# A change to a kernel

A Trainium2 kernel in raw Bass. Each change is traced through the code before it is run; then its result is given, and at the end why.

## The inputs

From the reference program:

~~~python
kernel_name = 'mk_adj_resnorm_d1_adj_r2_fb550d'
_drawn_inputs = setup_inputs
def setup_inputs(seed: int=0):
    np.random.seed(seed)
    _w = jnp.asarray
    def _rec_inputs():
        import jax
        import jax.numpy as jnp
        _gk = jax.random.key(seed)
        x = 7.22e-05 + 1 * jax.random.normal(jax.random.fold_in(_gk, 1), (2048, 512), jnp.float32)
        _w = (1.0 + jnp.arange(2048, dtype=jnp.float32)) ** (-0.5)
        _w = _w / _w.mean()
        _pij = jnp.clip(0.000976562 * _w[:, None] * _w[None, :], 0.0, 1.0)
        _a = jax.random.uniform(jax.random.fold_in(_gk, 2), (2048, 2048)) < _pij
        _a = jnp.logical_or(_a, jnp.swapaxes(_a, -1, -2))
        _a = jnp.logical_or(_a, jnp.eye(2048, dtype=bool))
        _af = _a.astype(jnp.float32)
        _d = jnp.maximum(_af.sum(-1), 1.0) ** (-0.5)
        _af = _af * _d[..., :, None] * _d[..., None, :]
        adj = _af
        return (x, adj)
    x, adj = _rec_inputs()
    def _L0_gnn_setup():
        import jax, jax.numpy as jnp
        import numpy as np
        N = 4096
        D = 512
        def adjacent_mat(adj):
            adj = adj + jnp.eye(adj.shape[0], dtype=adj.dtype)
            deg = jnp.sum(adj, axis=1)
            dinv = jnp.where(deg > 0, deg ** (-0.5), 0.0).astype(adj.dtype)
            return dinv[:, None] * adj * dinv[None, :]
        key = jax.random.key(seed)
        k1, k2 = jax.random.split(key)
        x = jax.random.normal(k1, (N, D), dtype=jnp.float32)
        Coefficient2 = 1e-08 * jnp.ones((N, N), dtype=jnp.float32)
        A = jax.random.uniform(k2, (N, N), dtype=jnp.float32)
        return {'x': x, 'Coefficient2': Coefficient2, 'A': A}
    _L0_gnn_all = _L0_gnn_setup()
    _L0_gnn_in = {k: v for k, v in _L0_gnn_all.items() if k in ()}
    del _L0_gnn_all
    return {'x': x, 'adj': adj}
def setup_inputs(seed=0):
    import zlib
    import numpy as np
    out = dict(_drawn_inputs(seed))
    spreads = {}
    factors = {}
    for name, (base, spread) in spreads.items():
        noise = np.random.default_rng([zlib.crc32(name.encode()), seed]).standard_normal(out[name].shape)
        drawn = base * np.exp(spread * noise) if base else spread * noise
        out[name] = jnp.asarray(drawn.astype(out[name].dtype))
    for name, factor in factors.items():
        out[name] = (out[name] * factor).astype(out[name].dtype)
    return out
~~~

## The kernel

This version passes the check below. Lines that stand in the diff are not repeated here, as marked.

~~~python
def build(nc, x, adj, out):
    from contextlib import ExitStack
    import concourse.bass as bass
    from concourse import mybir
    F32, F32R, BF16 = mybir.dt.float32, mybir.dt.float32r, mybir.dt.bfloat16
    ALU = mybir.AluOpType
    ACT = mybir.ActivationFunctionType
    AX = mybir.AxisListType
    P = 128
    N, D = x.shape
    NB = N // P
    G = 4
    NR = NB - G
    CB = 4
# ... lines 15 to 20 stand in the diff
    a_rows = adj.rearrange("(b p) n -> b p n", p=P)
    a_cols = adj.rearrange("(k p) (m c) -> m p k c", p=P, c=P)
    x_rows = x.rearrange("(b p) d -> b p d", p=P)
    out_rows = out.rearrange("(b p) d -> b p d", p=P)
    at_scratch = nc.dram_tensor("at_scratch", [NR, P, NB, P], F32).ap()
    ctx = ExitStack()
    with ctx:
        place = [16640]
        def at(name, shape, dt, offset):
            return nc.alloc_sbuf_tensor_at(name, shape, dt, offset=offset)
        def sb(name, shape, dt):
            size = F
            for n in shape[1:]:
                size *= n
            offset = place[0]
            place[0] += -(-size // 32) * 32
            return at(name, shape, dt, offset), offset
        def sem(name):
            return ctx.enter_context(nc.semaphore(name))
        u_hi, _ = sb("u_hi", [P, NB, D], F32R)
        u_lo, u_lo_at = sb("u_lo", [P, NB, D], F32R)
        x_in = at("x_in", [P, NB, D], F32, u_lo_at)
        z_hi, z_hi_at = sb("z_hi", [P, NB, D], F32R)
        z_lo, z_lo_at = sb("z_lo", [P, NB, D], F32R)
        w0_hi = at("w0_hi", [P, LOTS, G, P], F32R, z_hi_at)
        w0_lo = at("w0_lo", [P, LOTS, G, P], F32R, z_lo_at)
# ... lines 47 to 53 stand in the diff
        col_acc, col_acc_at = sb("col_acc", [P, NB, P], F32)
        x_res = at("x_res", [P, 2, D], F32, col_acc_at)
        y_out = at("y_out", [P, 2, D], F32, col_acc_at + 2 * D * F)
        ident, _ = sb("ident", [P, P], F32)
# ... lines 58 to 64 stand in the diff
        deg_pow, _ = sb("deg_pow", [P, NB], F32)
        dinv, _ = sb("dinv", [P, NB], F32)
        dinv_half, _ = sb("dinv_half", [P, NB], F32)
        stats, _ = sb("stats", [P, 2, 6], F32)
        mean_var, _ = sb("mean_var", [P, 2, 2], F32)
        var_eps, _ = sb("var_eps", [P, 2], F32)
# ... lines 71 to 83 stand in the diff
        s_hi0 = sem("g0_hi_ready")
# ... lines 85 to 92 stand in the diff
        s_pow = sem("deg_pow_made")
        s_dinv = sem("dinv_made")
        s_dhalf = sem("dinv_half_made")
        s_uh = sem("u_hi_ready")
        s_ul = sem("u_lo_ready")
        s_prod = sem("g0_step_done")
        s_row = [sem(f"row_loaded{s}") for s in range(2)]
        s_col = [sem(f"col_loaded{s}") for s in range(2)]
        s_stored = [sem(f"at_stored{s}") for s in range(2)]
        s_row2 = [sem(f"row_loaded_again{s}") for s in range(2)]
        s_at = [sem(f"at_reloaded{s}") for s in range(2)]
        s_xres = [sem(f"xres_loaded{s}") for s in range(2)]
        s_out = [sem(f"out_stored{s}") for s in range(2)]
        s_tr = sem("transposed")
        s_evac = sem("at_copied")
        s_diag = sem("diag_added")
        s_w = sem("w_summed")
        s_hi = sem("hi_ready")
        s_lo = sem("lo_ready")
        s_mm = sem("panel_done")
        s_zh = sem("z_hi_ready")
        s_zl = sem("z_lo_ready")
        s_res = sem("residual_added")
        s_stat = sem("stats_made")
        s_var = sem("var_made")
        s_veps = sem("var_eps_made")
        s_rstd = sem("rstd_made")
        s_y = sem("y_normalised")
        block = ctx.enter_context(nc.Block())
        def piece(t, k, b0, b1):
            slot, shift = k % DEPTH, 0
            if k >= NB - DEPTH:
                slot, shift = 2 + k % 2, k - DEPTH * ((k - NB + DEPTH) // 2)
            of = ((rows, cols), (rows_x, cols_x))[slot // 2][t]
            return of[:, slot % 2, b0 - shift:b1 - shift, :]
        def chunks_of(k):
            return [(b, min(b + CB, NB)) for b in range(k, NB, CB)]
        def mirrored(k):
            return NR <= k < NB - 1
        def chunk_at(k):
# ... lines 133 to 177 stand in the diff
                row_slot_free(p, NR // 2 - 1, j)
                sp.dma_start(rows[:, j].rearrange("p b c -> p (b c)"), a_rows[NR + j]).then_inc(s_row2[j], 16)
                sp.dma_start(x_res[:, j], x_rows[NR + j]).then_inc(s_xres[j], 16)
            for j in range(2):
                sp.wait_ge(s_lo, NC * (NR - 2 + j) + NC)
                sp.dma_start(cols[:, j], at_scratch[j]).then_inc(s_at[j], 16)
            def load_x(s, q, j):
                sp.wait_ge(s_res, s - 1)
                sp.dma_start(x_res[:, j], x_rows[q]).then_inc(s_xres[j], 16)
            def store(s, q, j):
                sp.wait_ge(s_y, s + 1)
                sp.dma_start(out_rows[q], y_out[:, j]).then_inc(s_out[j], 16)
            for s in range(2, G):
                sp.wait_ge(s_tr, NC * (NR + s - 1))
                sp.dma_start(rows[:, s % 2].rearrange("p b c -> p (b c)"), a_rows[NR + s]).then_inc(s_row2[s % 2], 16)
                load_x(s, NR + s, s % 2)
                store(s - 2, NR + s - 2, s % 2)
            for j in range(2):
                load_x(G + j, j, j)
                store(G - 2 + j, NB - 2 + j, j)
                sp.wait_ge(s_lo, NC * (NR + G + j) + NC)
                sp.dma_start(cols[:, j], at_scratch[2 + j]).then_inc(s_at[j], 16)
            with sp.Fori(1, NR // 2 - 1) as i:
                for j in range(2):
                    q = 2 * i + j
                    load_x(G + q, q, j)
                    store(G + q - 2, q - 2, j)
                    sp.wait_ge(s_lo, NC * (NB + q) + NC)
                    sp.dma_start(cols[:, j], at_scratch[q + 2]).then_inc(s_at[j], 16)
            for j in range(2):
                load_x(NB - 2 + j, NR - 2 + j, j)
                store(NB - 4 + j, NR - 4 + j, j)
            for j in range(2):
                store(NB - 2 + j, NR - 2 + j, j)
            for j in range(2):
                sp.wait_ge(s_out[j], 16 * (NB // 2))
        @block.gpsimd
        def _(pool):
            nc.gpsimd.memset(ones[:], 1.0).then_inc(s_const, 1)
            nc.gpsimd.memset(ident[:], 0.0).then_inc(s_const, 1)
            nc.gpsimd.memset(ident2[:], 0.0).then_inc(s_const, 1)
            nc.gpsimd.memset(mhalf[:], -0.5).then_inc(s_const, 1)
            nc.gpsimd.memset(col_acc[:], 0.0).then_inc(s_const, 1)
            pool.wait_ge(s_const, 5)
            for t, v in ((ident, 1.0), (ident2, 2.0)):
                nc.gpsimd.affine_select(out=t[:], in_=t[:], compare_op=ALU.not_equal, fill=v, base=0,
                                        pattern=[[-1, P]], channel_multiplier=1).then_inc(s_ident, 1)
            def invert_root(k):
                pool.wait_ge(s_safe, k + 1)
                nc.gpsimd.tensor_tensor(deg_pow[:, k:k + 1], deg_safe[:, k:k + 1], mhalf[:],
                                        ALU.pow).then_inc(s_pow, 1)
                pool.wait_ge(s_pow, k + 1)
# ... lines 230 to 244 stand in the diff
            with pool.Fori(0, NB // 2) as i:
                for j in range(2):
                    rstd_of(2 * i + j, j)
        @block.tensor
        def _(pe):
            def passes(out_, hi, lo, mov_hi, mov_lo, first, last):
                nc.tensor.matmul(out_, hi, mov_hi, start=first, stop=False)
                nc.tensor.matmul(out_, hi, mov_lo, start=False, stop=False)
                return nc.tensor.matmul(out_, lo, mov_hi, start=False, stop=last)
            def transposes(bank, src, s):
# ... lines 255 to 317 stand in the diff
                    if k // CB not in seen:
                        seen.add(k // CB)
                        pe.wait_ge(s_lo, NC * g + k // CB + 1)
                    between(n)
                    last = passes(acc[j], w_hi[:, j, k], w_lo[:, j, k], mov_hi[:, k], mov_lo[:, k],
                                  n == 0, n == NB - 1)
                last.then_inc(s_mm, 1)
# ... lines 325 to 337 stand in the diff
                if NC * q + c < 2:
                    pe.wait_ge(s_evac, NC * NR)
                else:
                    pe.wait_ge(s_lo, NC * (NR + q) + c - 1)
                transposes(c % 2, rows[:, q % 2, CB * c:CB * c + CB], s_tr)
            def ahead2(q):
                return lambda k: chunk2(q, AHEAD[k]) if k in AHEAD and q < G else None
            pe.wait_ge(s_zl, G + NR - 2)
            multiply(NR - 1, 1, u_hi, u_lo, ahead2(0))
            def z_last(n):
                if n == NB - 1:
                    pe.wait_ge(s_zl, NB)
                ahead2(1)(n)
            pe.wait_ge(s_zl, NB - 1)
            multiply(NR, 0, z_hi, z_lo, z_last, [k for k in range(NB) if k != NR - 1] + [NR - 1])
            for s in range(1, G):
                if s >= 2:
                    pe.wait_ge(s_res, s - 1)
                multiply(NR + s, s % 2, z_hi, z_lo, ahead2(s + 1))
            with pe.Fori(0, NR // 2) as i:
                for j in range(2):
                    s = G + 2 * i + j
                    pe.wait_ge(s_res, s - 1)
# ... lines 361 to 390 stand in the diff
            def high1(p, j, c):
                act.wait_ge(s_w, NC * p + c + 1)
                nc.scalar.activation(w_hi[:, j, CB * c:CB * c + CB], cols[:, j, CB * c:CB * c + CB],
                                     ACT.Copy).then_inc(s_hi, 1)
            def z_high(m, src):
                nc.scalar.activation(z_hi[:, m], src, ACT.Copy, scale=dinv_half[:, bass.ds(m, 1)]).then_inc(s_zh, 1)
            def panel1(p, j, mm):
                copy_at(p, j, 0)
                copy_at(p, j, 1)
                if mm is not None:
                    act.wait_ge(s_mm, mm)
                high1(p, j, 0)
                copy_at(p, j, 2)
                high1(p, j, 1)
# ... lines 405 to 422 stand in the diff
            def high2(q, c):
                act.wait_ge(s_tr, NC * (NR + q) + c + 1)
                nc.scalar.activation(w_hi[:, q % 2, CB * c:CB * c + CB], tp[c % 2], ACT.Copy).then_inc(s_hi, 1)
            def high3(q, i, j):
                act.wait_ge(s_at[j], 16 * i + 16)
                act.wait_ge(s_mm, NR + q - 1)
                for c in range(NC):
                    nc.scalar.activation(w_hi[:, j, CB * c:CB * c + CB], cols[:, j, CB * c:CB * c + CB],
                                         ACT.Copy).then_inc(s_hi, 1)
            for q in range(G):
                act.wait_ge(s_mm, NR + q - 1)
                for c in range(NC):
                    high2(q, c)
                if q == 0:
                    act.wait_ge(s_mm, NR)
                    z_high(NR - 1, acc[1])
            with act.Fori(0, (NB - G) // 2) as i:
                for j in range(2):
                    high3(G + 2 * i + j, i, j)
        @block.vector
        def _(dve):
            dve.wait_ge(s_ident, 2)
# ... lines 445 to 457 stand in the diff
                                        ALU.max).then_inc(s_safe, 1)
                nc.vector.tensor_scalar(deg_pos[:, k:k + 1], deg[:, k:k + 1], -one, None, ALU.is_gt).then_inc(s_pos, 1)
            def u_low(k):
# ... lines 461 to 498 stand in the diff
                    add(cols[:, j, CB * c:CB * c + CB], rows[:, j, CB * c:CB * c + CB],
                        cols[:, j, CB * c:CB * c + CB], s_w)
                dve.wait_ge(s_col[j], 16 * i + 16)
                add(cols[:, j, p], cols[:, j, p], ident2[:], s_diag)
                dve.wait_ge(s_diag, p + 1)
                sum_chunk(0)
                for c in range(1, NC):
                    sum_chunk(c)
                    low(p, j, c - 1, cols[:, j, CB * (c - 1):CB * c])
                low(p, j, NC - 1, cols[:, j, CB * (NC - 1):NB])
            def z_low(n, m, src):
# ... lines 510 to 524 stand in the diff
                    low(NR + q, q % 2, c, tp[c % 2])
            def low3(q, j):
                for c in range(NC):
                    low(NR + q, j, c, cols[:, j, CB * c:CB * c + CB])
            def finish(q, i, j, again):
                dve.wait_ge(s_xres[j], 16 * i + 16)
                if again:
                    dve.wait_ge(s_out[j], 16 * i)
                dve.wait_ge(s_mm, NR + q + 1)
                add(y_out[:, j], acc[j], x_res[:, j], s_res)
                dve.wait_ge(s_res, q + 1)
                nc.vector.bn_stats(stats[:, j], y_out[:, j]).then_inc(s_stat, 1)
                dve.wait_ge(s_ident, 2)
                dve.wait_ge(s_stat, q + 1)
                nc.vector.bn_aggr(mean_var[:, j], stats[:, j]).then_inc(s_var, 1)
                dve.wait_ge(s_var, q + 1)
                nc.vector.tensor_scalar(var_eps[:, j:j + 1], mean_var[:, j, 1:2], EPS, None, ALU.add).then_inc(s_veps, 1)
                dve.wait_ge(s_rstd, q + 1)
                nc.vector.tensor_scalar(y_out[:, j], y_out[:, j], mean_var[:, j, 0:1], rstd[:, j:j + 1],
                                        ALU.subtract, ALU.mult).then_inc(s_y, 1)
            low2(0)
            z_low(NB - 1, NR - 1, acc[1])
            for q in range(G):
                if q < G - 1:
                    low2(q + 1)
                else:
                    low3(q + 1, 0)
                finish(q, q // 2, q % 2, q >= 2)
            with dve.Fori(0, (NB - G) // 2 - 1) as i:
                for j in range(2):
                    q = G + 2 * i + j
                    low3(q + 1, 1 - j)
                    finish(q, G // 2 + i, j, True)
            low3(NB - 1, 1)
            finish(NB - 2, NB // 2 - 1, 0, True)
            finish(NB - 1, NB // 2 - 1, 1, True)
def kernel(x, adj):
    import numpy as np
    import concourse.bacc as bacc
    from concourse import mybir
    from concourse.bass_utils import run_bass_kernel_spmd
    nc = bacc.Bacc("TRN2", target_bir_lowering=False, num_devices=1)
    arrays = {"x": np.ascontiguousarray(x), "adj": np.ascontiguousarray(adj)}
    aps = [nc.dram_tensor(n, a.shape, mybir.dt.float32, kind="ExternalInput").ap() for n, a in arrays.items()]
    out = nc.dram_tensor("out", arrays["x"].shape, mybir.dt.float32, kind="ExternalOutput").ap()
    build(nc, *aps, out)
    return run_bass_kernel_spmd(nc, [arrays], core_ids=[0]).results[0]["out"]
~~~

## The check

Each version is built for the chip and then run in the instruction-level simulator with its race detector on. The run must end, and the outputs must be finite and agree with the reference within bounds. A version can fail by a data race, a semaphore race, a deadlock, NaN or inf, wrong values, a read of memory that it has not written, or a refusal by the build. The simulator fills memory that was never written with NaN and refuses most reads of bytes that still belong to an earlier tile.

## Change 1, to the kernel above

~~~diff
--- before.py
+++ after.py
@@ -15,6 +15,9 @@
     NC = NB // CB
     DEPTH = 4
     LOTS = 8
+    CLOSE = 6
+    STORE_FIRST_AFTER = 11
+    FIRST_SUM, FIRST_HIGH, FIRST_LOW = {0: (0, 1), 1: (2, 3)}, {0: (0,), 1: (1, 2), 2: (3,)}, {1: (1,), 2: (2, 3)}
     EPS = 1e-5
     TINY = 1e-30
     F = 4
@@ -47,7 +50,8 @@
         rows_x = at("rows_x", [P, DEPTH - 2, NB, P], F32, z_hi_at + LOTS * G * P * F)
         cols_x = at("cols_x", [P, DEPTH - 2, NB, P], F32, z_lo_at + LOTS * G * P * F)
         w_hi, w_hi_at = sb("w_hi", [P, 2, NB, P], F32R)
-        w_lo, _ = sb("w_lo", [P, 2, NB, P], F32R)
+        w_lo, w_lo_at = sb("w_lo", [P, 2, NB, P], F32R)
+        at_first = at("at_first", [P, NB, P], F32, w_lo_at + NB * P * F)
         junk = at("junk", [P, 2, NB, P], BF16, w_hi_at + NB * P * F)
         rows, _ = sb("rows", [P, 2, NB, P], F32)
         cols, _ = sb("cols", [P, 2, NB, P], F32)
@@ -58,7 +62,8 @@
         ident2, _ = sb("ident2", [P, P], F32)
         ones, _ = sb("ones", [P, 1], F32)
         mhalf, _ = sb("mhalf", [P, 1], F32)
-        row_sum, _ = sb("row_sum", [P, NB], F32)
+        row_sum, _ = sb("row_sum", [P, 2, NB], F32)
+        deg_part, _ = sb("deg_part", [P, NB], F32)
         deg, _ = sb("deg", [P, NB], F32)
         deg_pos, _ = sb("deg_pos", [P, NB], F32)
         deg_safe, _ = sb("deg_safe", [P, NB], F32)
@@ -71,13 +76,15 @@
         rstd, _ = sb("rstd", [P, 2], F32)
         ps = ctx.enter_context(nc.psum_tensor("ps", [P, 8, CB * P], F32))
         acc0 = [ps[:, m] for m in range(G)]
-        tp = [ps[:, n].rearrange("p (b c) -> p b c", c=P) for n in (G, G + 1, G + 3)]
+        tp = [ps[:, n].rearrange("p (b c) -> p b c", c=P) for n in (G, G + 1)]
         csum = ps[:, G + 2]
         acc = [ps[:, G + 3], ps[:, G + 2]]
         s_const = sem("constants_made")
         s_ident = sem("ident_made")
         s_rx = [sem(f"row_and_x_loaded{s}") for s in range(4)]
         s_c = [sem(f"col_part_loaded{s}") for s in range(4)]
+        s_r0 = [sem(f"row0_half_loaded{h}") for h in range(2)]
+        s_c0 = [sem(f"col0_half_loaded{h}") for h in range(2)]
         s_t0 = sem("g0_transposed")
         s_diag0 = sem("g0_diag_added")
         s_add0 = sem("g0_chunk_added")
@@ -85,8 +92,11 @@
         s_lo0 = sem("g0_lo_ready")
         s_hiw = sem("g0_mirror_hi_ready")
         s_rsum = sem("row_summed")
+        s_cnext = sem("col_acc_next_made")
+        s_cmid = sem("col_acc_near_made")
         s_cacc = sem("col_acc_made")
         s_ones = sem("col_sum_in_psum")
+        s_dpart = sem("deg_part_made")
         s_deg = sem("deg_made")
         s_safe = sem("deg_safe_made")
         s_pos = sem("deg_pos_made")
@@ -133,45 +143,73 @@
             return sum(len(chunks_of(j)) + mirrored(j) for j in range(k))
         def chunk_end(k):
             return chunk_at(k) + len(chunks_of(k))
+        def row_x_count(k):
+            return 32 * (k // 4) + (32 if k % 4 else 16)
+        def col_count(k):
+            return 16 * (k // 4) + (16 if k % 4 else 0)
+        def pieces_of(k):
+            cs = chunks_of(k)
+            if len(cs) == 1:
+                return [(k, NB, chunk_end(k))]
+            first = (len(cs) + 1) // 2
+            return [(k, cs[first - 1][1], chunk_at(k) + first), (cs[first][0], NB, chunk_end(k))]
+        def pieces_end(k):
+            return sum(len(pieces_of(j)) for j in range(k + 1))
+        HALF = NB // 2
         @block.sync
         def _(sp):
+            def load_first():
+                for h in range(2):
+                    sp.dma_start(rows[:, 0, HALF * h:HALF * h + HALF].rearrange("p b c -> p (b c)"),
+                                 a_rows[0, :, HALF * h * P:(HALF * h + HALF) * P]).then_inc(s_r0[h], 16)
+                for h in range(2):
+                    b = max(1, HALF * h)
+                    sp.dma_start(piece(1, 0, b, HALF * h + HALF), a_cols[0, :, b:HALF * h + HALF]).then_inc(s_c0[h], 16)
+                sp.dma_start(x_in[:, 0], x_rows[0]).then_inc(s_rx[0], 16)
             def load_step(k):
                 if k >= DEPTH:
                     sp.wait_ge(s_t0, chunk_end(k - DEPTH))
                 if DEPTH <= k < NB - DEPTH:
-                    sp.wait_ge(s_rsum, k - DEPTH + 1)
+                    sp.wait_ge(s_rsum, pieces_end(k - DEPTH))
                     sp.wait_ge(s_cacc, k - DEPTH + 1)
                     sp.wait_ge(s_lo0, k - DEPTH + 1)
                 sp.dma_start(piece(0, k, k, NB).rearrange("p b c -> p (b c)"),
                              a_rows[k, :, k * P:N]).then_inc(s_rx[k % 4], 16)
+                if k == DEPTH:
+                    sp.wait_ge(s_lo, NC)
                 if k < NB - 1:
                     sp.dma_start(piece(1, k, k + 1, NB), a_cols[k, :, k + 1:NB]).then_inc(s_c[k % 4], 16)
                 sp.dma_start(x_in[:, k], x_rows[k]).then_inc(s_rx[k % 4], 16)
-            for k in range(NB):
+            load_first()
+            for k in range(1, NB):
                 load_step(k)
-            for j in range(2):
+                if k == STORE_FIRST_AFTER:
+                    sp.wait_ge(s_evac, NC)
+                    sp.dma_start(at_scratch[0], at_first[:]).then_inc(s_stored[0], 16)
+            for j in (1, 0):
                 k = NB - 2 * DEPTH + j
                 sp.wait_ge(s_t0, chunk_end(k))
-                sp.wait_ge(s_rsum, k + 1)
+                sp.wait_ge(s_rsum, pieces_end(k))
                 sp.wait_ge(s_cacc, k + 1)
                 sp.wait_ge(s_lo0, k + 1)
-                sp.dma_start(rows[:, j].rearrange("p b c -> p (b c)"), a_rows[j]).then_inc(s_row[j], 16)
-                sp.dma_start(cols[:, j], a_cols[j]).then_inc(s_col[j], 16)
+                sp.dma_start(rows[:, j].rearrange("p b c -> p (b c)"), a_rows[2 - j]).then_inc(s_row[j], 16)
+                sp.dma_start(cols[:, j], a_cols[2 - j]).then_inc(s_col[j], 16)
             def store_at(p, j):
                 sp.wait_ge(s_evac, NC * p + NC)
                 sp.dma_start(at_scratch[p], rows[:, j]).then_inc(s_stored[j], 16)
             def row_slot_free(p, i, j):
                 sp.wait_ge(s_stored[j], 16 * i + 16)
                 sp.wait_ge(s_w, NC * p + NC)
-            with sp.Fori(0, NR // 2 - 1) as i:
+            def turn(p, i, j):
+                store_at(p, j)
+                row_slot_free(p, i, j)
+                sp.dma_start(rows[:, j].rearrange("p b c -> p (b c)"), a_rows[p + 2]).then_inc(s_row[j], 16)
+                sp.wait_ge(s_lo, NC * p + NC)
+                sp.dma_start(cols[:, j], a_cols[p + 2]).then_inc(s_col[j], 16)
+            turn(1, 0, 1)
+            with sp.Fori(1, NR // 2 - 1) as i:
                 for j in range(2):
-                    p = 2 * i + j
-                    store_at(p, j)
-                    row_slot_free(p, i, j)
-                    sp.dma_start(rows[:, j].rearrange("p b c -> p (b c)"),
-                                 a_rows[p + 2]).then_inc(s_row[j], 16)
-                    sp.wait_ge(s_lo, NC * p + NC)
-                    sp.dma_start(cols[:, j], a_cols[p + 2]).then_inc(s_col[j], 16)
+                    turn(2 * i + j, i, j)
             for j in range(2):
                 p = NR - 2 + j
                 store_at(p, j)
@@ -230,15 +268,23 @@
                 pool.wait_ge(s_pos, k + 1)
                 nc.gpsimd.tensor_tensor(dinv[:, k:k + 1], deg_pow[:, k:k + 1], deg_pos[:, k:k + 1],
                                         ALU.mult).then_inc(s_dinv, 1)
-            for k in range(NB + 1):
-                if k >= 1:
-                    invert_root(k - 1)
+            def accumulate(k, b0, b1, chunks, signal):
+                pool.wait_ge(s_add0, chunks)
+                return nc.gpsimd.tensor_tensor(col_acc[:, b0:b1], col_acc[:, b0:b1], piece(0, k, b0, b1),
+                                               ALU.add).then_inc(signal, 1)
+            for k in range(NB):
+                n = chunk_at(k)
+                b = k + 2
                 if k < NB - 1:
-                    pool.wait_ge(s_add0, chunk_end(k))
                     if k >= 1:
                         pool.wait_ge(s_cacc, k)
-                    nc.gpsimd.tensor_tensor(col_acc[:, k + 1:NB], col_acc[:, k + 1:NB], piece(0, k, k + 1, NB),
-                                            ALU.add).then_inc(s_cacc, 1)
+                    accumulate(k, k + 1, b, n + 1, s_cnext)
+                if len(chunks_of(k)) > 2:
+                    b = k + 2 * CB
+                    accumulate(k, k + 2, b, n + 2, s_cmid)
+                invert_root(k)
+                if b < NB:
+                    accumulate(k, b, NB, chunk_end(k), s_cacc)
             def rstd_of(q, j):
                 pool.wait_ge(s_veps, q + 1)
                 nc.gpsimd.tensor_tensor(rstd[:, j:j + 1], var_eps[:, j:j + 1], mhalf[:], ALU.pow).then_inc(s_rstd, 1)
@@ -255,63 +301,86 @@
                 for b in range(src.shape[1]):
                     last = nc.tensor.transpose(tp[bank][:, b], src[:, b], ident[:])
                 last.then_inc(s, 1)
-            def bank_free(n):
-                if n >= 3:
-                    pe.wait_ge(s_add0, n - 2)
-            def transpose_step(k):
-                n = chunk_at(k)
-                pe.wait_ge(s_rx[k % 4], 32 * (k // 4) + 32)
-                if k < NB - 1:
-                    pe.wait_ge(s_c[k % 4], 16 * (k // 4) + 16)
-                for b0, b1 in chunks_of(k):
-                    bank_free(n)
-                    for b in range(b0, b1):
-                        src = piece(0 if b == k else 1, k, b, b + 1)[:, 0]
-                        last = nc.tensor.transpose(tp[n % 3][:, b - b0], src, ident[:])
-                    last.then_inc(s_t0, 1)
-                    n += 1
+            def transpose_chunk(k, n, b0, b1):
+                if n < 2:
+                    pe.wait_ge(s_evac, n + NC - 1)
+                else:
+                    pe.wait_ge(s_add0, n - 1)
+                if k == 0:
+                    pe.wait_ge(s_c0[(b1 - 1) // HALF], 16)
+                elif b0 == k:
+                    pe.wait_ge(s_rx[k % 4], row_x_count(k))
+                    if k < NB - 1:
+                        pe.wait_ge(s_c[k % 4], col_count(k))
+                for b in range(b0, b1):
+                    src = piece(0 if b == k else 1, k, b, b + 1)[:, 0]
+                    last = nc.tensor.transpose(tp[n % 2][:, b - b0], src, ident[:])
+                last.then_inc(s_t0, 1)
             def mirror_step(k):
                 n = chunk_end(k)
                 pe.wait_ge(s_add0, n)
-                transposes(n % 3, piece(0, k, k + 1, NB), s_t0)
+                transposes(n % 2, piece(0, k, k + 1, NB), s_t0)
             def col_sums(k):
-                pe.wait_ge(s_cacc, k)
+                pe.wait_ge(s_cnext, k)
                 pe.wait_ge(s_deg, k)
                 nc.tensor.matmul(csum[:, k:k + 1], col_acc[:, k], ones[:], start=True, stop=True).then_inc(s_ones, 1)
-            def multiply0(k):
-                pe.wait_ge(s_ul, k + 1)
-                pe.wait_ge(s_lo0, k + 1)
-                if k > NR:
-                    pe.wait_ge(s_add0, chunk_end(k - 1) + 1)
-                for m in range(G):
+            def multiply0(k, m):
+                if m == 0:
+                    pe.wait_ge(s_ul, k + 1)
+                    pe.wait_ge(s_lo0, k + 1)
+                    if k > NR:
+                        pe.wait_ge(s_add0, chunk_end(k - 1) + 1)
+                if m < G:
                     last = passes(acc0[m], w0_hi[:, k % LOTS, m], w0_lo[:, k % LOTS, m], u_hi[:, k], u_lo[:, k],
                                   k == 0, k == NB - 1)
-                last.then_inc(s_prod, 1)
+                    if m == G - 1:
+                        last.then_inc(s_prod, 1)
+                else:
+                    pe.wait_ge(s_lo, k // CB + 1)
+                    last = passes(acc[0], w_hi[:, 0, k], w_lo[:, 0, k], u_hi[:, k], u_lo[:, k],
+                                  k == 0, k == NB - 1)
+                    if k == NB - 1:
+                        last.then_inc(s_mm, 1)
             def chunk1(p, i, j, c):
                 if c == 0:
                     pe.wait_ge(s_row[j], 16 * i + 16)
                 n = NC * p + c
-                if isinstance(n, int) and n < 2:
+                if isinstance(n, int) and n < NC + 2:
                     pe.wait_ge(s_add0, chunk_end(NB - 1))
                 else:
                     pe.wait_ge(s_evac, n - 1)
                 transposes(c % 2, rows[:, j, CB * c:CB * c + CB], s_tr)
             pe.wait_ge(s_ident, 2)
-            for k in range(NB + 1):
-                if k >= 2:
-                    col_sums(k - 1)
+            for c in range(NC):
+                pe.wait_ge(s_r0[CB * c // HALF], 16)
+                if c >= 2:
+                    pe.wait_ge(s_evac, c - 1)
+                transposes(c % 2, rows[:, 0, CB * c:CB * c + CB], s_tr)
+            for k in range(NB):
+                if k >= 1:
+                    col_sums(k)
                 if k >= 1 and mirrored(k - 1):
                     mirror_step(k - 1)
-                if k < NB:
-                    transpose_step(k)
+                if k <= CLOSE:
+                    done = k - 1
                 else:
-                    chunk1(0, 0, 0, 0)
-                    chunk1(0, 0, 0, 1)
-                if k >= 2:
-                    multiply0(k - 2)
-            chunk1(0, 0, 0, 2)
-            multiply0(NB - 1)
-            chunk1(0, 0, 0, 3)
+                    done = k - 2 if k > CLOSE + 1 else -1
+                products = list(range(G + 1)) if done >= 0 else []
+                for n, (b0, b1) in enumerate(chunks_of(k)):
+                    if n >= 2 and products:
+                        multiply0(done, products.pop(0))
+                    transpose_chunk(k, chunk_at(k) + n, b0, b1)
+                for m in products:
+                    multiply0(done, m)
+            chunk1(1, 0, 1, 0)
+            chunk1(1, 0, 1, 1)
+            for m in range(G + 1):
+                multiply0(NB - 2, m)
+            chunk1(1, 0, 1, 2)
+            multiply0(NB - 1, 0)
+            chunk1(1, 0, 1, 3)
+            for m in range(1, G + 1):
+                multiply0(NB - 1, m)
             def multiply(g, j, mov_hi, mov_lo, between, order=range(NB)):
                 seen = set()
                 for n, k in enumerate(order):
@@ -325,13 +394,14 @@
             AHEAD = {1: 0, 4: 1, 7: 2, 10: 3}
             def ahead1(p, i, j):
                 return lambda k: chunk1(p, i, j, AHEAD[k]) if k in AHEAD else None
-            multiply(0, 0, u_hi, u_lo, ahead1(1, 0, 1))
-            with pe.Fori(0, NR // 2 - 1) as i:
-                for j in (1, 0):
-                    p = 2 * i + 2 - j
-                    n_i, n_j = (i + 1, 0) if j == 1 else (i + 1, 1)
+            multiply(1, 1, u_hi, u_lo, ahead1(2, 0, 0))
+            with pe.Fori(0, NR // 2 - 2) as i:
+                for j in range(2):
+                    p = 2 * i + 2 + j
                     pe.wait_ge(s_zl, G + p - 1)
-                    multiply(p, j, u_hi, u_lo, ahead1(p + 1, n_i, n_j))
+                    multiply(p, j, u_hi, u_lo, ahead1(p + 1, i + 1, 1 - j))
+            pe.wait_ge(s_zl, G + NR - 3)
+            multiply(NR - 2, 0, u_hi, u_lo, ahead1(NR - 1, NR // 2 - 1, 1))
             def chunk2(q, c):
                 if c == 0:
                     pe.wait_ge(s_row2[q % 2], 16 * (q // 2) + 16)
@@ -361,30 +431,39 @@
                     multiply(NR + s, j, z_hi, z_lo, lambda n: None)
         @block.scalar
         def _(act):
-            for k in range(NB + 1):
+            for c in range(NC):
+                act.wait_ge(s_tr, c + 1)
+                nc.scalar.activation(at_first[:, CB * c:CB * c + CB], tp[c % 2], ACT.Copy).then_inc(s_evac, 1)
+            def high_first(c):
+                act.wait_ge(s_w, c + 1)
+                nc.scalar.activation(w_hi[:, 0, CB * c:CB * c + CB], cols[:, 0, CB * c:CB * c + CB],
+                                     ACT.Copy).then_inc(s_hi, 1)
+            for k in range(NB):
                 if k >= 1 and mirrored(k - 1):
                     j = k - 1
                     act.wait_ge(s_t0, chunk_end(j) + 1)
                     act.wait_ge(s_prod, NB - LOTS)
-                    nc.scalar.activation(w0_hi[:, k % LOTS:LOTS, j - NR], tp[chunk_end(j) % 3][:, 0:NB - k],
+                    nc.scalar.activation(w0_hi[:, k % LOTS:LOTS, j - NR], tp[chunk_end(j) % 2][:, 0:NB - k],
                                          ACT.Copy).then_inc(s_hiw, 1)
-                if k >= 1:
-                    act.wait_ge(s_dinv, k)
-                    nc.scalar.activation(u_hi[:, k - 1], x_in[:, k - 1], ACT.Copy,
-                                         scale=dinv[:, k - 1:k]).then_inc(s_uh, 1)
-                if k < NB:
+                if k >= 2:
+                    act.wait_ge(s_rsum, pieces_end(k - 2))
+                for t, (b0, b1, chunks) in enumerate(pieces_of(k)):
                     if k < NR:
-                        act.wait_ge(s_add0, chunk_end(k))
+                        act.wait_ge(s_add0, chunks)
                     else:
                         act.wait_ge(s_diag0, k - NR + 1)
-                    if k >= LOTS:
-                        act.wait_ge(s_prod, k - LOTS + 1)
-                    b = max(k, NR)
-                    nc.scalar.activation(w0_hi[:, k % LOTS, b - NR:G], piece(0, k, b, NB), ACT.Copy).then_inc(s_hi0, 1)
-                    if k >= 2:
-                        act.wait_ge(s_rsum, k - 1)
-                    nc.scalar.activation(junk[:, k % 2, 0:NB - k], piece(0, k, k, NB), ACT.Copy,
-                                         accum_out=row_sum[:, k:k + 1]).then_inc(s_rsum, 1)
+                    nc.scalar.activation(junk[:, k % 2, b0:b1], piece(0, k, b0, b1), ACT.Copy,
+                                         accum_out=row_sum[:, t, k:k + 1]).then_inc(s_rsum, 1)
+                if k >= LOTS:
+                    act.wait_ge(s_prod, k - LOTS + 1)
+                b = max(k, NR)
+                nc.scalar.activation(w0_hi[:, k % LOTS, b - NR:G], piece(0, k, b, NB), ACT.Copy).then_inc(s_hi0, 1)
+                if k == 0:
+                    act.wait_ge(s_rx[0], row_x_count(0))
+                act.wait_ge(s_dinv, k + 1)
+                nc.scalar.activation(u_hi[:, k], x_in[:, k], ACT.Copy, scale=dinv[:, k:k + 1]).then_inc(s_uh, 1)
+                for c in FIRST_HIGH.get(k, ()):
+                    high_first(c)
             def copy_at(p, j, c):
                 act.wait_ge(s_tr, NC * p + c + 1)
                 nc.scalar.activation(rows[:, j, CB * c:CB * c + CB], tp[c % 2], ACT.Copy).then_inc(s_evac, 1)
@@ -405,18 +484,17 @@
                 copy_at(p, j, 3)
                 high1(p, j, 2)
                 high1(p, j, 3)
-            panel1(0, 0, None)
+            panel1(1, 1, None)
             act.wait_ge(s_prod, NB)
             act.wait_ge(s_dhalf, 1)
             for m in range(G):
                 z_high(NR + m, acc0[m])
-            panel1(1, 1, None)
+            act.wait_ge(s_mm, 1)
+            z_high(0, acc[0])
             def step1(p, j):
                 panel1(p + 1, 1 - j, p)
                 act.wait_ge(s_mm, p + 1)
                 z_high(p, acc[j])
-            act.wait_ge(s_mm, 1)
-            z_high(0, acc[0])
             with act.Fori(0, NR // 2 - 1) as i:
                 for j in (1, 0):
                     step1(2 * i + 2 - j, j)
@@ -445,13 +523,20 @@
             def add(out_, a, b, s):
                 return nc.vector.tensor_tensor(out_, a, b, ALU.add).then_inc(s, 1)
             def degrees(k):
-                dve.wait_ge(s_rsum, k + 1)
+                two = len(pieces_of(k)) == 2
+                made, signal = (deg_part, s_dpart) if two else (deg, s_deg)
+                dve.wait_ge(s_rsum, pieces_end(k) - two)
                 if k == 0:
-                    nc.vector.tensor_scalar(deg[:, 0:1], row_sum[:, 0:1], 0.5, None, ALU.mult).then_inc(s_deg, 1)
+                    nc.vector.tensor_scalar(made[:, 0:1], row_sum[:, 0, 0:1], 0.5, None, ALU.mult).then_inc(signal, 1)
                 else:
                     dve.wait_ge(s_ones, k)
-                    nc.vector.tensor_scalar(deg[:, k:k + 1], csum[:, k:k + 1], row_sum[:, k:k + 1], 0.5, ALU.add,
-                                            ALU.mult).then_inc(s_deg, 1)
+                    nc.vector.tensor_scalar(made[:, k:k + 1], csum[:, k:k + 1], row_sum[:, 0, k:k + 1], 0.5, ALU.add,
+                                            ALU.mult).then_inc(signal, 1)
+                if two:
+                    dve.wait_ge(s_rsum, pieces_end(k))
+                    dve.wait_ge(s_dpart, k + 1)
+                    nc.vector.tensor_scalar(deg[:, k:k + 1], row_sum[:, 1, k:k + 1], 0.5, deg_part[:, k:k + 1],
+                                            ALU.mult, ALU.add).then_inc(s_deg, 1)
                 dve.wait_ge(s_deg, k + 1)
                 one = 1.0 if k < NR else 0.0
                 nc.vector.tensor_scalar(deg_safe[:, k:k + 1], deg[:, k:k + 1], one, TINY, ALU.add,
@@ -461,38 +546,53 @@
                 dve.wait_ge(s_uh, k + 1)
                 nc.vector.scalar_tensor_tensor(u_lo[:, k], x_in[:, k], dinv[:, k:k + 1], u_hi[:, k], ALU.mult,
                                                ALU.subtract).then_inc(s_ul, 1)
-            for k in range(NB + 1):
-                if k >= 1:
-                    degrees(k - 1)
-                if k >= 1 and mirrored(k - 1):
-                    dve.wait_ge(s_hiw, k - NR)
-                    nc.vector.tensor_tensor(w0_lo[:, k % LOTS:LOTS, k - 1 - NR], tp[chunk_end(k - 1) % 3][:, 0:NB - k],
-                                            w0_hi[:, k % LOTS:LOTS, k - 1 - NR], ALU.subtract).then_inc(s_add0, 1)
-                if k < NB:
-                    dve.wait_ge(s_rx[k % 4], 32 * (k // 4) + 32)
-                    n = chunk_at(k)
-                    for b0, b1 in chunks_of(k):
-                        dve.wait_ge(s_t0, n + 1)
-                        w = piece(0, k, b0, b1)
-                        add(w, tp[n % 3][:, 0:b1 - b0], w, s_add0)
-                        n += 1
-                    if k >= NR:
-                        diag = piece(0, k, k, k + 1)[:, 0]
-                        dve.wait_ge(s_add0, n)
-                        add(diag, diag, ident2[:], s_diag0)
-                if k >= 1:
-                    u_low(k - 1)
-                if k < NB:
-                    b = max(k, NR)
-                    dve.wait_ge(s_hi0, k + 1)
-                    nc.vector.tensor_tensor(w0_lo[:, k % LOTS, b - NR:G], piece(0, k, b, NB),
-                                            w0_hi[:, k % LOTS, b - NR:G], ALU.subtract).then_inc(s_lo0, 1)
-            dve.wait_ge(s_dinv, NB)
-            nc.vector.tensor_scalar(dinv_half[:], dinv[:], 0.5, None, ALU.mult).then_inc(s_dhalf, 1)
             def low(g, j, c, src):
                 dve.wait_ge(s_hi, NC * g + c + 1)
                 nc.vector.tensor_tensor(w_lo[:, j, CB * c:CB * c + CB], src, w_hi[:, j, CB * c:CB * c + CB],
                                         ALU.subtract).then_inc(s_lo, 1)
+            def sum_first(c):
+                b = CB * c
+                if c == 0:
+                    dve.wait_ge(s_add0, 1)
+                    add(cols[:, 0, 0], rows[:, 0, 0], ident2[:], s_diag)
+                    b = 1
+                dve.wait_ge(s_evac, c + 1)
+                add(cols[:, 0, b:CB * c + CB], at_first[:, b:CB * c + CB], cols[:, 0, b:CB * c + CB], s_w)
+            for k in range(NB):
+                if k >= 1 and mirrored(k - 1):
+                    dve.wait_ge(s_hiw, k - NR)
+                    nc.vector.tensor_tensor(w0_lo[:, k % LOTS:LOTS, k - 1 - NR], tp[chunk_end(k - 1) % 2][:, 0:NB - k],
+                                            w0_hi[:, k % LOTS:LOTS, k - 1 - NR], ALU.subtract).then_inc(s_add0, 1)
+                if k == 1:
+                    dve.wait_ge(s_rx[0], row_x_count(0))
+                    u_low(0)
+                    low(0, 0, 0, cols[:, 0, 0:CB])
+                if k >= 1:
+                    dve.wait_ge(s_rx[k % 4], row_x_count(k))
+                n = chunk_at(k)
+                for t, (b0, b1) in enumerate(chunks_of(k)):
+                    dve.wait_ge(s_t0, n + 1)
+                    w = piece(0, k, b0, b1)
+                    add(w, tp[n % 2][:, 0:b1 - b0], w, s_add0)
+                    n += 1
+                    if k >= 2 and t == min(1, len(chunks_of(k)) - 1):
+                        u_low(k - 1)
+                if k >= NR:
+                    diag = piece(0, k, k, k + 1)[:, 0]
+                    dve.wait_ge(s_add0, n)
+                    add(diag, diag, ident2[:], s_diag0)
+                for c in FIRST_SUM.get(k, ()):
+                    sum_first(c)
+                degrees(k)
+                b = max(k, NR)
+                dve.wait_ge(s_hi0, k + 1)
+                nc.vector.tensor_tensor(w0_lo[:, k % LOTS, b - NR:G], piece(0, k, b, NB),
+                                        w0_hi[:, k % LOTS, b - NR:G], ALU.subtract).then_inc(s_lo0, 1)
+                for c in FIRST_LOW.get(k, ()):
+                    low(0, 0, c, cols[:, 0, CB * c:CB * c + CB])
+            u_low(NB - 1)
+            dve.wait_ge(s_dinv, NB)
+            nc.vector.tensor_scalar(dinv_half[:], dinv[:], 0.5, None, ALU.mult).then_inc(s_dhalf, 1)
             def panel1(p, i, j):
                 def sum_chunk(c):
                     dve.wait_ge(s_evac, NC * p + c + 1)
@@ -510,15 +610,15 @@
                 dve.wait_ge(s_zh, n + 1)
                 nc.vector.scalar_tensor_tensor(z_lo[:, m], src, dinv_half[:, bass.ds(m, 1)], z_hi[:, m], ALU.mult,
                                                ALU.subtract).then_inc(s_zl, 1)
-            panel1(0, 0, 0)
+            dve.wait_ge(s_stored[0], 16)
+            panel1(1, 0, 1)
             for m in range(G):
                 z_low(m, NR + m, acc0[m])
-            panel1(1, 0, 1)
             z_low(G, 0, acc[0])
             with dve.Fori(0, NR // 2 - 1) as i:
                 for j in (1, 0):
                     p = 2 * i + 2 - j
-                    panel1(p + 1, i + 1, 1 - j)
+                    panel1(p + 1, i + (1 - j), 1 - j)
                     z_low(G + p, p, acc[j])
             def low2(q):
                 for c in range(NC):
~~~

### Trace

1. The diff, in order.
 - Constants: CLOSE=6, STORE_FIRST_AFTER=11, FIRST_* tables.
 - `at_first` overlays `w_lo[:,1]`; `row_sum` gains a halves axis; `deg_part` is new.
 - `tp` loses bank 7 and keeps banks 4 and 5.
 - New semaphores: s_r0, s_c0, s_cnext, s_cmid, s_dpart.
 - Sync: row 0 and column 0 load in halves, `x_in[:, 0]` alone signals `s_rx[0]`; counts move to `row_x_count`/`col_count`; panel 0 leaves the turn loop.
 - Pool: `col_acc` sums split in three.
 - PE: panel 0 transposed first; its product becomes m=4 of `multiply0` in bank 7.
 - ACT and DVE: `high_first`, `sum_first`, split row sums, `u_low` moved.

2. Numbers. NB=16, NR=12, G=4, NC=4. Chunks per step: 4 for k=0..3, 3 for 4..7, 2 for 8..11, 1 for 12..15, plus a mirror at 12..14. `chunk_end(0)`=4, `chunk_at(8)`=28. `pieces_end(0)`=2, `pieces_end(11)`=24, `pieces_end(15)`=28.

3. Does losing a tp bank collide? Chunk n uses `tp[n % 2]` and waits `s_add0 >= n-1`, which is the add of chunk n-2. For n=0 and 1 the waits are `s_evac` 3 and 4, the copies of the first panel's chunks 2 and 3. A mirror waits `s_add0 >= n`, and chunk n+2 waits for its DVE read. The first chunks of panel 1 wait for `chunk_end(NB - 1)`=43. Banks 4 and 5 hold.

4. Bank 7 now accumulates panel 0 from done=0 to 15, start at k==0, with no other user. Bank 6 takes csum until step 15; `multiply(1, 1)` uses it after the products, whose `s_ul` chain follows degrees(15). Closed by `pe.wait_ge(s_ul, k + 1)`.

5. Is there a deadlock around step 1? DVE's `u_low(0)` needs `s_uh` 1, which needs dinv 1, from Pool after degrees(0) in DVE step 0. `low(0,0,0)` needs `s_hi` 1, from `high_first(0)` after `s_w` 1, given by `sum_first(0)` in DVE step 0. PE step k≥2 places `multiply0(k-1, 0)` after two transposed chunks, and DVE gives `u_low(k-1)` after the second add. No cycle. Load 4 of cols waits `s_lo >= 4`, reached at DVE step 2, using data loaded by steps 0..2.

6. Column sums. Block k gets row k-1 through `s_cnext`; earlier rows come under `pool.wait_ge(s_cacc, k)`. Nothing waits on `s_cmid`, so its completion is inferred from the later `s_cacc` increment. The Trainium skill's GPSIMD page says the cores are not synchronised between instructions, but each core works its own 16 partitions in FIFO order, and completion needs all eight cores. The inference holds for partition-aligned sums. Every k≤13 increments `s_cacc`, since b≤15; k=14 needs none.

7. `deg_part` is written before use under `s_dpart >= k+1` for k<12; k≥12 writes `deg` directly. `row_sum[:, t, k:k+1]` has its `s_rsum` wait. `at_first` is stored before w_lo slot 1 is reused: `dve.wait_ge(s_stored[0], 16)`.
 `cols[:,0,0]`, not loaded, is written by `sum_first(0)` before the first read. That write signals only `s_diag`, so ACT relies on DVE's FIFO completion; a small doubt, not a finding.

8. Now the counts of `s_rx`. For k=0 only x increments: 16. For k=4 the row and x bring it to 48; k=8 gives 80; k=12 gives 112. `row_x_count` agrees. `col_count` gives 16, 32, 48 for k=4, 8, 12, and 16 more than 16*(k//4) for k%4 != 0. The totals are right.

9. Can another DMA meet the wait for 16? The x wait for k=0 stands on ACT after the `s_hi0` copy (`act.wait_ge(s_rx[0], row_x_count(0))`) and on DVE at k == 1. In the old code PE waited for 32, row and x together, before transposing step 0, so every `s_t0` of that step implied x had landed. Now PE at k == 0 waits only on `s_c0` and, earlier, `s_r0`.

10. The next DMA on `s_rx[0]` is the row load of `load_step(4)`. Its waits are `s_t0 >= 4`, `s_rsum >= 2`, `s_cacc >= 1`, `s_lo0 >= 1`. Each one traced:
 - `s_t0` 4: PE, after r0 and c0 only.
 - `s_rsum` 2: ACT's two row sums, before its x wait.
 - `s_cacc` 1: Pool, after four adds and invert_root(0), which needs degrees(0), hence only row sums.
 - `s_lo0` 1: DVE at the end of step 0, after `s_hi0` 1, which ACT signals before its x wait.
 None follows the arrival of `x_in[:, 0]`. The `s_lo` wait comes only after the row DMA has been issued.

11. So the x DMA of step 0 and the row DMA of step 4 can both be in flight on `s_rx[0]`, and 16 may be made of increments of either. Both are issued from sync, but the Trainium skill's DMA page says completion is not FIFO per issuing engine, and that two DMAs in flight on one semaphore let a wait pass early. ACT could then read `x_in[:, 0]` before it landed.

12. Do other slots share this? For k%4 != 0, PE waits the full row-and-x count before `s_t0`, so load k+4 follows it. For k=4 and 8 PE waits 48 and 80 likewise: `elif b0 == k: pe.wait_ge(s_rx[k % 4], row_x_count(k))`. For 12 the increments to 80 are already ordered by PE's wait. Only k=0 is open. `s_r0` and `s_c0` have one DMA each.

13. Weighing. Banks, counts, deadlock order and values close. The remaining fault is that the wait for 16 on `s_rx[0]` can be met by the step 4 row load as well as by x of step 0. In ordinary timing x lands long before, so values would probably be right, but a detector that goes by ordering should report a semaphore race early in the run. The residual doubt is whether it treats two DMAs of one queue as ordered.

Verdict before the run: it fails with a semaphore race (chance of passing: 17 in 100).

### Result

The version failed with a semaphore race.

~~~text
SemaphoreRace: SP (I-104) increments semaphore 102:row_and_x_loaded0 from 16 to 32 and is not ordered after Activation (I-2038)'s wait for it >= 16, which can be met by SP (I-90) (incremented it to 16) and also by this update: on hardware the wait may pass after either.
~~~

## Trying a fix

Steps 9 to 11 found this: semaphore 102 is `s_rx[0]`, SP I-90 the x load of step 0, I-104 the step 4 row load, I-2038 ACT's wait. SP must wait for that x before issuing the row load; this also covers DVE's identical wait.

~~~diff
--- before.py
+++ after.py
@@ -170,4 +170,6 @@
                 if k >= DEPTH:
                     sp.wait_ge(s_t0, chunk_end(k - DEPTH))
+                if k == DEPTH:
+                    sp.wait_ge(s_rx[0], row_x_count(0))
                 if DEPTH <= k < NB - DEPTH:
                     sp.wait_ge(s_rsum, pieces_end(k - DEPTH))
~~~

The increment from 16 to 32 then follows the one increment that both engines' waits counted, so it need not follow those waits themselves. No count changes: `row_x_count(4)` stays 48. No cycle arises, because the x load has no wait in front of it. The remaining risk is a second fault later in the run, such as `s_cmid`, which nobody waits on, or the moved panel order; the printed counts there agree. Chance of passing: 84 in 100.

The patched version passed the check.

The passing run confirms the cause and the forecast; the patched version was not run on a chip. The patch cures the fault: x of step 0 has landed before row 4 may add to `s_rx[0]`. It keeps the whole change, and gives up only the freedom to issue the row load of step 4, and the loads behind it on sync, while that x is in flight. The counts stay as they were.

## Why change 1 failed

The Trainium skill's DMA page gives the rule: when two transfers in flight share a semaphore, a wait can pass on increments of the later one while the earlier one has not landed. Before the change PE waited for 32, row and x together, before transposing step 0, so the next load on `s_rx[0]` followed the arrival of x.

By that page, per-engine increments of the row load could fill the count before all of x landed, so a chip could read stale x.

The trace in hindsight. The verdict was right. Steps 9 to 11 decided it: the wait for 16, the four waits of load 4, and the row DMA sharing `s_rx[0]`. Recounted and correct: 28 chunks before step 8, 43 in all, `pieces_end` of 2, 24 and 28, and 16, 48, 80, 112 on `s_rx[0]`.

Step 5 is false in "PE step k≥2 places `multiply0(k-1, 0)`": with CLOSE=6 that holds up to k=6; step 7 multiplies nothing and steps 8 to 15 take k-2. Its "after two transposed chunks" and "after the second add" hold up to k=11; steps 12 to 15 have one chunk and one chunk add of their own, and the product and `u_low(k-1)` follow those. Step 9's "waits only on `s_c0`" and step 10's "after r0 and c0 only" leave out that PE at k == 0 also waits on `s_evac` and `s_add0`; neither follows the arrival of x, so the finding stands.

The result settles step 13's doubt: the checker does not order a later DMA's increment after an earlier DMA's increment because both are issued from sync. The doubt in step 7 about `cols[:,0,0]` and the inference in step 6 about `s_cmid` drew no report in the patched version, which keeps those lines; about the chip that settles nothing.

To carry over. When a change lowers, moves or drops a wait on a semaphore that a later DMA also increments, list the waits before that DMA. For each wait that does not count its increment, check that the increment is ordered after that wait, or after the increments which that wait counted; otherwise add such an order or give one of the transfers its own semaphore.
